# A change to a kernel

A Trainium2 kernel in raw Bass. Each change is traced through the code before it is run; then its result is given, and at the end why.

## The inputs

From the reference program:

~~~python
kernel_name = 'mk_gnn_preln_d2_gnn_r8_3f8e70'
~~~

The reference program's inputs, by name, type and shape:

~~~text
x: float32 [12500, 64]
src: int32 [212500]
dst: int32 [212500]
edge_attr_64: float32 [212500, 64]
L0_gnn_Wl: float32 [3, 64, 64]
L0_gnn_Wr: float32 [3, 64, 64]
L0_gnn_b: float32 [3, 64]
L1_gnn_W0: float32 [128, 64]
L1_gnn_b0: float32 [64]
L1_gnn_W1: float32 [64, 64]
L1_gnn_b1: float32 [64]
L1_gnn_W2: float32 [64, 64]
L1_gnn_b2: float32 [64]
~~~

## The kernel

This version passes the check below. Parts that the changes do not touch are left out, as marked.

~~~python
from contextlib import ExitStack
import concourse.bass as bass
from concourse import mybir
F32 = mybir.dt.float32
F16 = mybir.dt.float16
BF16 = mybir.dt.bfloat16
F8 = mybir.dt.float8e4
F8E5 = mybir.dt.float8e5
I32 = mybir.dt.int32
U8 = mybir.dt.uint8
U16 = mybir.dt.uint16
ALU = mybir.AluOpType
ACT = mybir.ActivationFunctionType
AX = mybir.AxisListType
N = 12500
E = 212500
D = 64
LAYERS = 3
EPS = 1e-5
GP = 125
GT = N // GP
GE = E // GP
P = 128
LO = 125
HI = N // LO
G = 5
NB = 26
DB = 375
BLOCK = DB + LO
SUBS = BLOCK // LO
SKEW = 3
DENSE = NB * DB
TILES_D = DENSE // LO
TILES_S = HI - TILES_D
NG = N // G
NT = NG // LO
DG = DB // G
HI2 = HI // 2
HALF = HI2 * G
COLS = HALF + G
NO_COL = 510
WORDS = HI2 * DB
# ... lines 43 to 47 left out
W = TRI * PER_GROUP
C_WORDS = 63
L_WORDS = 32
ONE_E5 = 0x3C
BYTE_STEP = 0x20
PS_SLOTS = 2
ROW = 425
ROWS = E // ROW
ROW_SLOTS = 13
HEADS = 4
# ... lines 58 to 63 stand in the diff
MAX_H = 60000.0
CHUNKS = 5
CHUNK = HI // CHUNKS
CHUNK_WORDS = WORDS // CHUNKS
SR = 17
NS = E // (LO * SR)
SPAN = 152
S_WORDS = SPAN // 4
SE_WORDS = N + SPAN
GC = TILES_S + 1
FIRST_S = NS - GC
SP_FIRST = DENSE - 2 * LO
SP_COLS = N - SP_FIRST + SPAN
# ... lines 77 to 82 left out
assert HEADS * LO * ROW == E and NO_COL % G == 0 and NT * LO * G == N and PARTS[-1][1] * LO >= NB * DG
assert all(h % CHUNK != CHUNK - 1 and h < HI - 1 for h in PACED)
assert LO * SR * NS == E and TILES_S == NB - 1 - SKEW and ROW * ROWS == E
def dense_path(nc, x, src, dst, attr, Wl, Wr, b, W0, b0, W1, b1, W2, b2, out, verdict, used, kept):
    with ExitStack() as ctx:
        def sb(name, shape, dt=F32, stack=ctx):
            return stack.enter_context(nc.sbuf_tensor(name, shape, dt))
        def pb(name, shape, dt=F32, stack=ctx):
            return stack.enter_context(nc.psum_tensor(name, shape, dt))
        def sem(name, stack=ctx):
            used.append(stack.enter_context(nc.semaphore(name)))
            return used[-1]
        def pool_dma_sem(name):
            return kept.enter_context(nc.semaphore(name))
        matrix = nc.dram_tensor("matrix", (NB, P, WORDS), U16).ap()
# ... lines 98 to 103 stand in the diff
        low = sb("low", [P, NG], F16)
        col = sb("col", [P, NG], F16)
        rel_word = sb("rel_word", [LO, NS * SR], U16)
        rel_value = sb("rel_value", [LO, NS * SR], BF16)
        base_i = sb("base_i", [1, NS], I32)
        base_sp = sb("base_sp", [1, GC], I32)
        gidx = sb("gidx", [P, GC * SR], I32)
        ident = sb("ident", [P, P])
        wl = sb("wl", [P, LAYERS, D])
        wr = sb("wr", [D + 1, LAYERS, D])
        w0a = sb("w0a", [P, D])
        w0v = sb("w0v", [D, D])
        w1 = sb("w1", [D, D])
        w2 = sb("w2", [D, D])
        b01 = sb("b01", [D, 2])
        b2_bc = sb("b2_bc", [LO, D])
        flags = sb("flags", [P, 4])
        ps_build = [pb(f"ps_build{i}", [P, 2, 512]) for i in range(PS_SLOTS)]
        ps_S = [pb(f"ps_S{i}", [P, 512]) for i in range(2)]
# ... lines 123 to 128 stand in the diff
        with ExitStack() as part:
            def psb(name, shape, dt=F32):
# ... lines 131 to 137 stand in the diff
            lim = lim_all[0:LO, :]
            ones = psb("ones", [1, P])
# ... lines 140 to 145 stand in the diff
            row_i = psb("row_i", [LO, NT], I32)
            begin_f = psb("begin_f", [LO, NT])
            begin_i = psb("begin_i", [LO, NT], I32)
            rows_all = psb("rows", [P, ROW_SLOTS, ROW], I32)
            rows = rows_all[0:LO, :, :]
# ... lines 151 to 157 stand in the diff
            off_T = lim_all[:, :].bitcast(BF16)
# ... lines 159 to 166 stand in the diff
                :, EQ_SLOTS * NG // 2:EQ_SLOTS * NG // 2 + HT_SLOTS // 2 * BLOCK].rearrange("p (s c) -> p s c", c=BLOCK)
            hT_sb = [a[:, k, :] for a in (hT_own, hT_more) for k in range(HT_SLOTS // 2)]
            prep_sems = []
            def ps(name):
                prep_sems.append(sem("p_" + name, part))
                return prep_sems[-1]
            ld_x, ld_heads, ld_w = ps("ld_x"), ps("ld_heads"), ps("ld_w")
            heads_f_ok, under_ok, heads_ps, row_ok, begin_ok, c_ok = (
# ... lines 175 to 193 stand in the diff
            @block.sync
# ... lines 195 to 216 stand in the diff
                for t in range(NB):
# ... lines 218 to 232 stand in the diff
            @block.gpsimd
            def _(pool):
                nc.gpsimd.iota(lim, pattern=[[G, NG]], base=0, channel_multiplier=0).then_inc(limits_ok, 1)
# ... lines 236 to 241 stand in the diff
                nc.gpsimd.memset(ident[:, :], 0.0).then_inc(pool_step, 1)
                nc.gpsimd.memset(flags[:, :], 0.0).then_inc(constants, 1)
# ... lines 244 to 341 stand in the diff
                def step(ins):
                    count[0] += 1
                    ins.then_inc(dve_step, 1)
                    dve.wait_ge(dve_step, count[0])
# ... lines 346 to 410 stand in the diff
                                        turn[:, 0, 0:LATE_TURNS].unsqueeze(2).broadcast_to((1, LATE_TURNS, LATE)), ALU.is_lt).then_inc(dve_step, 1)
                nc.vector.tensor_scalar(below[0:1, nl:nl + FIRST_S], base_f[:, 0:FIRST_S], float(DENSE - SPAN), None, ALU.is_gt).then_inc(dve_step, 1)
                nc.vector.tensor_tensor(below[0:1, nl + FIRST_S:nl + NS], base_f[:, FIRST_S:NS], turn[:, 1, 0:GC], ALU.is_lt).then_inc(dve_step, 1)
                nc.vector.tensor_scalar(base_f[:, FIRST_S:NS], base_f[:, FIRST_S:NS], -float(SP_FIRST), 0.0, ALU.add, ALU.max).then_inc(dve_step, 1)
                count[0] += 4
                dve.wait_ge(dve_step, count[0])
# ... lines 417 to 453 stand in the diff
        def counts(a, q):
            row = a[0:LO, (q // 2) * DB:(q // 2 + 1) * DB].bitcast(F8)
            return row.rearrange("p (w b) -> p w b", b=2)[:, :, q % 2]
        def tile_of(q):
            return q // 2 + HI2 * (q % 2)
        rcb = sb("rcb", [P, BLOCK])
        hT_in = sb("hT_in", [D + 1, BLOCK])
        h_rows = sb("h_rows", [LO, SUBS, D])
        scaled = sb("scaled", [P, BLOCK])
        hT_out = hT_in[0:D, :]
        halves = sb("halves", [LO, SUBS, 2 * D], F16)
        big = sb("big", [LO, SUBS, D])
        top = sb("top", [LO, 2])
        S_sp = sb("S_sp", [P, SP_COLS])
        ramp_s = sb("ramp_s", [LO, SR, S_WORDS], U16)
        here_s = sb("here_s", [LO, SR, S_WORDS], U16)
        onehot_s = sb("onehot_s", [P, 3, SR, S_WORDS], I32)
        chunk_in = [[sem(f"chunk_in{l}_{c}") for c in range(CHUNKS)] for l in range(1, LAYERS)]
        def load_chunk(sp, l, t, c):
            at = slice(c * CHUNK_WORDS, (c + 1) * CHUNK_WORDS)
            sp.dma_start(A0[:, at], matrix[bass.ds(t, 1), :, at].rearrange("o p c -> (o p) c")).then_inc(chunk_in[l - 1][c], 16)
        def hold(eng, turns, sem_, value, *more):
# ... lines 476 to 503 left out
        def gather_pool(pool, nd, l, G2, pace):
            nc.gpsimd.memset(S_sp[:, :], 0.0).then_inc(nd.gzero, 1)
            for g in range(GC):
                if g >= 2:
                    pool.wait_ge(nd.gsummed, g - 1)
                for r in range(SR):
                    if r >= 1:
                        pool.wait_ge(*pace(g, r))
                    nc.gpsimd.indirect_dma_start(
                        out=G2[g % 2][:, 2 * D * r:2 * D * (r + 1)], out_offset=None, in_=h_tab[l][:, :],
                        in_offset=bass.IndirectOffsetOnAxis(ap=gidx[:, SR * g + r:SR * g + r + 1], axis=0)).then_inc(nd.gath[g % 2], 16)
# ... lines 515 to 626 left out
        with ExitStack() as part:
# ... lines 628 to 639 left out
            byte_of, word_i, shift, base, value = (
# ... lines 641 to 679 left out
            def _(sp):
                def body(m, par):
                    i = m * 2 + par
                    if does(i, 1):
                        hold(sp, sp_turns, act_evacuated, i * (UNITS - BATCHES))
                        hold(sp, sp_turns, dve_evacuated, i * BATCHES)
                        for c in range(CHUNKS):
                            at = slice(c * CHUNK_WORDS, (c + 1) * CHUNK_WORDS)
                            sp.dma_start(matrix[bass.ds(i - 1, 1), :, at].rearrange("o p c -> (o p) c"),
                                         A[1 - par][:, at]).then_inc(a_stored[1 - par], 16)
# ... lines 690 to 692 left out
                        node_sp_store(sp, nd, 0, i - 2)
                    if does(i, 1):
                        node_sp_load_turned(sp, nd, 0, i - 1)
                    if fixed(i) and i == NB:
                        sp.wait_ge(a_stored[0], 16 * CHUNKS * (NB // 2))
# ... lines 698 to 703 stand in the diff
            @block.gpsimd
            def _(pool):
                nc.gpsimd.iota(ramp[:, :, :], pattern=[[0, W], [1, C_WORDS]], base=0, channel_multiplier=0).then_inc(ramp_ok, 1)
# ... lines 707 to 712 stand in the diff
            @block.tensor
            def _(pe):
                pe.wait_ge(ramp_ok, 5)
                def body(m, par):
                    i = m * 2 + par
# ... lines 718 to 749 left out
            def _(act):
# ... lines 751 to 768 left out
            def _(dve):
# ... lines 770 to 773 left out
                    def step(ins, k):
                        ins.then_inc(code_step, 1)
                        dve.wait_ge(code_step, i * 8 + k)
# ... lines 777 to 842 left out
        SE = A1S[:, :]
# ... lines 844 to 1229 left out
def general_path(nc, x, src, dst, attr, Wl, Wr, b, W0, b0, W1, b1, W2, b2, out):
    with ExitStack() as ctx:
        def sb(name, shape, dt=F32):
            return ctx.enter_context(nc.sbuf_tensor("g_" + name, shape, dt))
        def pb(name, shape, dt=F32):
            return ctx.enter_context(nc.psum_tensor("g_" + name, shape, dt))
        def sem(name):
            return ctx.enter_context(nc.semaphore("g_" + name))
# ... lines 1238 to 1240 left out
        X = sb("X", [GP, GT, D])
        H = sb("H", [GP, GT, D])
        S = sb("S", [GP, GT, D + 1])
        rcnt = sb("rcnt", [GP, GT])
        stat = sb("stat", [GP, 2, GT])
        src_i = sb("src_i", [GP, GE], I32)
        dst_i = sb("dst_i", [GP, GE], I32)
        ident = sb("ident", [GP, GP])
        earlier = sb("earlier", [GP, GP])
# ... lines 1250 to 1264 left out
        w1 = sb("w1", [D, D])
        w2 = sb("w2", [D, D])
        bias = sb("bias", [GP, LAYERS + 1, D])
# ... lines 1268 to 1391 left out
                        def step(ins, k):
                            ins.then_inc(dve_step, 1)
                            dve.wait_ge(dve_step, 6 * j + k)
# ... lines 1395 to 1461 left out
                        def step(ins, k):
                            ins.then_inc(dve_step, 1)
                            dve.wait_ge(dve_step, 3 * t + 2 + k)
# ... lines 1465 to 1538 left out
~~~

## The check

Each version is built for the chip and then run in the instruction-level simulator with its race detector on. The run must end, and the outputs must be finite and agree with the reference within bounds. A version can fail by a data race, a semaphore race, a deadlock, NaN or inf, wrong values, a read of memory that it has not written, or a refusal by the build. The simulator fills memory that was never written with NaN and refuses most reads of bytes that still belong to an earlier tile.

## Change 1, to the kernel above

~~~diff
--- before.py
+++ after.py
@@ -58,6 +58,13 @@
 EQ_SLOTS = 3
 HT_SLOTS = 6
 PARTS = ((0, 8), (8, 12), (12, 16))
+LANDS = ((0, 8), (8, 16), (16, 20))
+BEGINS = ((0, 10), (10, 16), (16, 20))
+HEAD_PARTS = ((0, 8), (8, 20))
+TURNED = (13, 20)
+FLAT = E // LO
+VALUE_BITS = 0x4270
+VALUE_STEP = 10
 COUNT_MAX = 15.5
 A_SCALE = 512.0
 LOW_SCALE = 2048.0
@@ -98,6 +105,7 @@
         h_T = [nc.dram_tensor(f"h_T{i}", (D, NB * BLOCK), F32).ap() for i in range(LAYERS)]
         rcnt_d = nc.dram_tensor("rcnt_d", (1, NB * BLOCK), F32).ap()
         rcnt_n = nc.dram_tensor("rcnt_n", (1, N), F32).ap()
+        packed = nc.dram_tensor("packed", (E,), I32).ap()
         h_tab = [nc.dram_tensor(f"h_tab{i}", (N, 2 * D), F16).ap() for i in range(LAYERS)]
         H_all = [sb(f"H{i}", [P, HI, 2 * D], F16) for i in range(2)]
         H = [h[0:LO, :, :] for h in H_all]
@@ -123,6 +131,7 @@
         ps_mix = pb("ps_mix", [P, 512])
         ps_turn = pb("ps_turn", [P, 512])
         constants = sem("constants")
+        tab_stored, cnt_stored = sem("tab_stored"), sem("cnt_stored")
         sp_turns, act_turns, pe_turns, pool_turns = sem("sp_turns"), sem("act_turns"), sem("pe_turns"), sem("pool_turns")
         def by_tile(a):
             return a.rearrange("(h p) d -> p h d", p=LO)
@@ -131,7 +140,7 @@
                 return sb("p_" + name, shape, dt, part)
             X = psb("X", [LO, HI, D])
             Y = psb("Y", [LO, HI, D])
-            stat = psb("stat", [LO, 3, HI])
+            bias_c = psb("bias_c", [P, 4])
             heads_i = psb("heads_i", [LO, HEADS], I32)
             heads_f = psb("heads_f", [LO, HEADS])
             lim_all = psb("lim", [P, NG], U16)
@@ -140,6 +149,7 @@
             ones_h = psb("ones_h", [P, 1], BF16)
             limit_i = psb("limit_i", [LO, NT], I32)
             limit = psb("limit", [LO, NT])
+            limit_no = psb("limit_no", [LO, NT])
             turn_i = psb("turn_i", [1, 2, NB], I32)
             turn = psb("turn", [1, 2, NB])
             row_f = psb("row_f", [LO, NT])
@@ -151,7 +161,12 @@
             below = psb("below", [LO, 512])
             work = psb("work", [P, 3, NT, P])
             ws_f, off, hi_f = (work[0:LO, k, :, :] for k in range(3))
-            ws, wd = ws_f.bitcast(I32), off.bitcast(I32)
+            window = ws_f.bitcast(I32)
+            halfwords = window.rearrange("p t e -> p (t e)").bitcast(U16).rearrange("p (t e k) -> p t e k", t=NT, k=2)
+            w_src, w_dst = halfwords[:, :, :, 0], halfwords[:, :, :, 1]
+            staged = H_all[1][0:LO, :, :].rearrange("p h d -> p (h d)").bitcast(I32)
+            src_c, dst_c, pair = (staged[:, FLAT * k:FLAT * (k + 1)] for k in range(3))
+            pair_halves = pair.bitcast(U16).rearrange("p (c k) -> p c k", k=2)
             under = [work[0:LO, k, :, :].rearrange("p t e -> p (t e)").bitcast(BF16)[:, q * NG:(q + 1) * NG]
                      for k in (0, 2) for q in range(2)]
             ok = X[:, 0:2 * NT, :].rearrange("p h d -> p (h d)").rearrange("p (t e) -> p t e", t=NT)
@@ -159,8 +174,9 @@
             equal = rows_all[:, :, :].rearrange("p s c -> p (s c)").bitcast(BF16)[:, 0:EQ_SLOTS * NG].rearrange(
                 "p (s c) -> p s c", s=EQ_SLOTS)
             rel_i = psb("rel_i", [LO, NS, SR], I32)
+            rel_n = rel_i[:, :, :].rearrange("p s r -> p (s r)")
+            rel_half = rel_n.bitcast(U16).rearrange("p (c k) -> p c k", k=2)[:, :, 0]
             base_f = psb("base_f", [1, NS])
-            Y2 = X[:, :, :].rearrange("p h d -> p (h d)")
             cnt = psb("cnt", [LO, NT, G])
             hT_own = psb("hT_own", [D, HT_SLOTS // 2, BLOCK])
             hT_more = rows_all[0:D, :, :].rearrange("p s c -> p (s c)").bitcast(F32)[
@@ -175,19 +191,22 @@
                 ps("heads_f_ok"), ps("under_ok"), ps("heads_ps"), ps("row_ok"), ps("begin_ok"), ps("c_ok"))
             row_in = [pool_dma_sem(f"p_row_in{i}") for i in range(ROW_SLOTS)]
             row_used, limits_ok = ps("row_used"), ps("limits_ok")
-            dst_in, src_in = pool_dma_sem("p_dst_in"), [pool_dma_sem(f"p_src_in{i}") for i in range(len(PARTS))]
-            idx_turned, idx_copied, dve_step, act_step = ps("idx_turned"), ps("idx_copied"), ps("dve_step"), ps("act_step")
+            pk_in = [pool_dma_sem(f"p_pk_in{i}") for i in range(len(LANDS))]
+            ld_dst, ld_src, paired, pk_stored = ps("ld_dst"), ps("ld_src"), ps("paired"), ps("pk_stored")
+            idx_turned, idx_copied, dve_step = ps("idx_turned"), ps("idx_copied"), ps("dve_step")
             varied, rooted, normed, h_turned, h_copied = (
                 ps("varied"), ps("rooted"), ps("normed"), ps("h_turned"), ps("h_copied"))
             h_stored = [ps(f"h_stored{i}") for i in range(HT_SLOTS)]
-            squared, centred, cnt_ok, cnt_stored, pool_step, halved = (
-                ps("squared"), ps("centred"), ps("cnt_ok"), ps("cnt_stored"), ps("pool_step"), ps("halved"))
+            squared, centred, cnt_ok, pool_step, halved = (
+                ps("squared"), ps("centred"), ps("cnt_ok"), ps("pool_step"), ps("halved"))
+            tiles_ok, apart, biases = ps("tiles_ok"), ps("apart"), ps("biases")
             off_ok, off_turned, off_copied, equal_ok, counted_ok = (
                 ps("off_ok"), ps("off_turned"), ps("off_copied"), ps("equal_ok"), ps("counted_ok"))
             ld_gidx, gidx_zero, rows_h = ps("ld_gidx"), ps("gidx_zero"), ps("rows_h")
             ld_rel, base_f_ok, base_ps = ps("ld_rel"), ps("base_f_ok"), ps("base_ps")
             ps_off = [ps_build[i][:, 1, :] for i in range(2)]
             ps_cnt = ps_turn[0:LO, 128:128 + NT * G]
+            mean, spread = ps_turn[0:LO, 256:256 + HI], ps_turn[0:LO, 384:384 + HI]
             block = part.enter_context(nc.Block())
             def fours(first, last):
                 return [(t, min(t + 4, last)) for t in range(first, last, 4)]
@@ -195,22 +214,13 @@
             def _(sp):
                 sp.dma_start(heads_i[:, :], dst.rearrange("(p k c) -> p k c", k=HEADS, c=ROW)[:, :, 0],
                              allow_slow_non_contiguous=True).then_inc(ld_heads, 16)
-                sp.dma_start(X[:, :, :], by_tile(x)).then_inc(ld_x, 16)
+                sp.dma_start(dst_c, dst.rearrange("(p c) -> p c", p=LO)).then_inc(ld_dst, 16)
+                sp.dma_start(X[:, 0:HI2, :], by_tile(x)[:, 0:HI2, :]).then_inc(ld_x, 16)
+                sp.wait_ge(paired, 2)
+                sp.dma_start(packed.rearrange("(p c) -> p c", p=LO), pair).then_inc(pk_stored, 16)
                 sp.dma_start(base_i[:, :], dst.rearrange("(o s c) -> o s c", o=1, c=LO * SR)[:, :, 0],
                              allow_slow_non_contiguous=True).then_inc(ld_rel, 16)
                 sp.dma_start(rel_i[:, :, :], dst.rearrange("(s p r) -> p s r", p=LO, r=SR)).then_inc(ld_rel, 16)
-                sp.dma_start(wl[0:D, :, :], Wl.rearrange("l i o -> i l o")).then_inc(ld_w, 16)
-                sp.dma_start(wl[D:P, :, :], Wl.rearrange("l i o -> i l o")).then_inc(ld_w, 16)
-                sp.dma_start(wr[0:D, :, :], Wr.rearrange("l i o -> i l o")).then_inc(ld_w, 16)
-                sp.dma_start(wr[D:D + 1, :, :], b.unsqueeze(0)).then_inc(ld_w, 16)
-                sp.dma_start(w0a[0:D, :], W0[0:D, :]).then_inc(ld_w, 16)
-                sp.dma_start(w0a[D:P, :], W0[0:D, :]).then_inc(ld_w, 16)
-                sp.dma_start(w0v[:, :], W0[D:2 * D, :]).then_inc(ld_w, 16)
-                sp.dma_start(w1[:, :], W1).then_inc(ld_w, 16)
-                sp.dma_start(w2[:, :], W2).then_inc(ld_w, 16)
-                sp.dma_start(b01[:, 0:1], b0.unsqueeze(1)).then_inc(ld_w, 16)
-                sp.dma_start(b01[:, 1:2], b1.unsqueeze(1)).then_inc(ld_w, 16)
-                sp.dma_start(b2_bc[:, :], b2.unsqueeze(0).broadcast_to((LO, D))).then_inc(ld_w, 16)
                 sp.wait_ge(gidx_zero, 1)
                 sp.dma_start(gidx[0:LO, :].rearrange("p (s r) -> p s r", r=SR),
                              src.rearrange("(s p r) -> p s r", p=LO, r=SR)[:, FIRST_S:NS, :]).then_inc(ld_gidx, 16)
@@ -218,15 +228,14 @@
                     sp.wait_ge(h_copied, t + 1)
                     sp.dma_start(h_T[0][:, BLOCK * t:BLOCK * (t + 1)], hT_sb[t % HT_SLOTS]).then_inc(h_stored[t % HT_SLOTS], 16)
                 sp.wait_ge(rows_h, 1)
-                sp.dma_start(h_tab[0].rearrange("(h p) d -> p h d", p=LO), H[0][:, :, :]).then_inc(ld_gidx, 16)
+                sp.dma_start(h_tab[0].rearrange("(h p) d -> p h d", p=LO), H[0][:, :, :]).then_inc(tab_stored, 16)
                 sp.wait_ge(cnt_ok, 1)
                 sp.dma_start(rcnt_n.rearrange("o (t p f) -> (o p) t f", p=LO, f=G), cnt[:, :, :]).then_inc(cnt_stored, 16)
                 sp.wait_ge(cnt_stored, 16)
                 blocks = rcnt_d.rearrange("o (b c) -> (o b) c", c=BLOCK)
                 sp.dma_start(blocks[:, 0:DB], rcnt_n[:, 0:DENSE].rearrange("o (b c) -> (o b) c", c=DB)).then_inc(cnt_stored, 16)
                 sp.dma_start(blocks[SKEW:NB - 1, DB:BLOCK], rcnt_n[:, DENSE:N].rearrange("o (b c) -> (o b) c", c=LO)).then_inc(cnt_stored, 16)
-                sp.wait_ge(cnt_stored, 48)
-                sp.wait_ge(ld_gidx, 32)
+                sp.wait_ge(ld_gidx, 16)
                 for k in range(HT_SLOTS):
                     sp.wait_ge(h_stored[k], 16 * len(range(k, NB, HT_SLOTS)))
                 sp.wait_ge(ld_w, 16 * 12)
@@ -236,6 +245,8 @@
                 nc.gpsimd.iota(limit_i[:, :], pattern=[[LO * G, NT]], base=0, channel_multiplier=G).then_inc(limits_ok, 1)
                 nc.gpsimd.iota(turn_i[:, 0, :], pattern=[[DB, NB]], base=0, channel_multiplier=0).then_inc(limits_ok, 1)
                 nc.gpsimd.iota(turn_i[:, 1, :], pattern=[[LO, NB]], base=SP_FIRST, channel_multiplier=0).then_inc(limits_ok, 1)
+                for k, value in enumerate((float(NO_COL), -float(LO // 2), float(NO_COL - G // 2), -float(LO // 2) / LO)):
+                    nc.gpsimd.memset(bias_c[:, k:k + 1], value).then_inc(biases, 1)
                 nc.gpsimd.memset(ones_h[:, :], 1.0).then_inc(constants, 1)
                 nc.gpsimd.memset(ones[:, :], 1.0).then_inc(constants, 1)
                 nc.gpsimd.memset(gidx[:, :], 0).then_inc(gidx_zero, 1)
@@ -244,98 +255,144 @@
                 pool.wait_ge(pool_step, 1)
                 nc.gpsimd.affine_select(out=ident[:, :], in_=ident[:, :], compare_op=ALU.not_equal, fill=1.0,
                                         base=0, pattern=[[-1, P]], channel_multiplier=1).then_inc(constants, 1)
-                pool.wait_ge(row_ok, 1)
-                for t in range(NT):
-                    if t >= ROW_SLOTS:
-                        pool.wait_ge(row_used, t - ROW_SLOTS + 1)
-                    nc.gpsimd.indirect_dma_start(
-                        out=rows[:, t % ROW_SLOTS, :], out_offset=None, in_=dst.rearrange("(r c) -> r c", c=ROW),
-                        in_offset=bass.IndirectOffsetOnAxis(ap=row_i[:, t:t + 1], axis=0)).then_inc(row_in[t % ROW_SLOTS], 16)
-                pool.wait_ge(begin_ok, 1)
-                for t in range(NT):
-                    nc.gpsimd.indirect_dma_start(
-                        out=wd[:, t, :], out_offset=None, in_=dst.unsqueeze(1),
-                        in_offset=bass.IndirectOffsetOnAxis(ap=begin_i[:, t:t + 1], axis=0)).then_inc(dst_in, 16)
-                for k, (first, last) in enumerate(PARTS):
+                for k, (first, last) in enumerate(HEAD_PARTS):
+                    pool.wait_ge(row_ok, k + 1)
                     for t in range(first, last):
+                        if t >= ROW_SLOTS:
+                            pool.wait_ge(row_used, t - ROW_SLOTS + 1)
                         nc.gpsimd.indirect_dma_start(
-                            out=ws[:, t, :], out_offset=None, in_=src.unsqueeze(1),
-                            in_offset=bass.IndirectOffsetOnAxis(ap=begin_i[:, t:t + 1], axis=0)).then_inc(src_in[k], 16)
-                pool.wait_ge(dst_in, 16 * NT)
-                for k, (first, last) in enumerate(PARTS):
-                    pool.wait_ge(src_in[k], 16 * (last - first))
+                            out=rows[:, t % ROW_SLOTS, :], out_offset=None, in_=dst.rearrange("(r c) -> r c", c=ROW),
+                            in_offset=bass.IndirectOffsetOnAxis(ap=row_i[:, t:t + 1], axis=0)).then_inc(row_in[t % ROW_SLOTS], 16)
+                pool.wait_ge(pk_stored, 16)
+                for k, (first, last) in enumerate(BEGINS):
+                    pool.wait_ge(begin_ok, k + 1)
+                    for t in range(first, last):
+                        part_ = [t < end for _, end in LANDS].index(True)
+                        nc.gpsimd.indirect_dma_start(
+                            out=window[:, t, :], out_offset=None, in_=packed.unsqueeze(1),
+                            in_offset=bass.IndirectOffsetOnAxis(ap=begin_i[:, t:t + 1], axis=0)).then_inc(pk_in[part_], 16)
+                for k, (first, last) in enumerate(LANDS):
+                    pool.wait_ge(pk_in[k], 16 * (last - first))
             @block.tensor
             def _(pe):
                 pe.wait_ge(constants, 4)
                 pe.wait_ge(under_ok, HEADS)
-                for t in range(NT):
-                    for k in range(HEADS):
-                        last = nc.tensor.matmul(ps_turn[0:LO, t:t + 1], under[k][:, LO * t:LO * (t + 1)], ones_h[0:LO, :],
-                                                start=k == 0, stop=k == HEADS - 1)
-                last.then_inc(heads_ps, 1)
+                for part_ in HEAD_PARTS:
+                    for t in range(*part_):
+                        for k in range(HEADS):
+                            last = nc.tensor.matmul(ps_turn[0:LO, t:t + 1], under[k][:, LO * t:LO * (t + 1)], ones_h[0:LO, :],
+                                                    start=k == 0, stop=k == HEADS - 1)
+                    last.then_inc(heads_ps, 1)
                 pe.wait_ge(base_f_ok, 1)
                 nc.tensor.matmul(ps_mix[0:LO, 0:NS], ones[:, 0:LO], base_f[:, :], start=True, stop=True).then_inc(base_ps, 1)
-                pe.wait_ge(normed, 1)
-                for t in range(NB):
-                    if t >= 2:
-                        pe.wait_ge(h_copied, t - 1)
-                    tiles = [3 * t, 3 * t + 1, 3 * t + 2, t - SKEW + TILES_D if SKEW <= t < NB - 1 else 0]
-                    for k in range(SUBS):
-                        last = nc.tensor.transpose(ps_build[t % 2][0:D, 0, LO * k:LO * (k + 1)], Y[:, tiles[k], :], ident[0:LO, 0:LO])
-                    last.then_inc(h_turned, 1)
-                pe.wait_ge(off_ok, 1)
-                for n, (first, last_) in enumerate(fours(0, NT)):
-                    if n >= 2:
-                        pe.wait_ge(off_copied, n - 1)
+                def turn_h(first, last_):
                     for t in range(first, last_):
-                        last = nc.tensor.transpose(ps_off[n % 2][:, LO * (t - first):LO * (t - first + 1)], off[:, t, :],
-                                                   ident[0:LO, 0:LO])
-                    last.then_inc(off_turned, 1)
-                n = 0
-                for k, part_ in enumerate(PARTS):
-                    if k == 1:
-                        for f in range(G):
-                            pe.wait_ge(equal_ok, f + 1)
-                            for t in range(NT):
-                                last = nc.tensor.matmul(ps_cnt[:, NT * f + t:NT * f + t + 1], equal[:, f % EQ_SLOTS, LO * t:LO * (t + 1)],
-                                                        ones_h[:, :], start=True, stop=True)
-                            last.then_inc(counted_ok, 1)
+                        if t >= 2:
+                            pe.wait_ge(h_copied, t - 1)
+                        tiles = [3 * t, 3 * t + 1, 3 * t + 2, t - SKEW + TILES_D if SKEW <= t < NB - 1 else 0]
+                        for k in range(SUBS):
+                            last = nc.tensor.transpose(ps_build[t % 2][0:D, 0, LO * k:LO * (k + 1)], Y[:, tiles[k], :], ident[0:LO, 0:LO])
+                        last.then_inc(h_turned, 1)
+                def turn_off():
+                    for n, (first, last_) in enumerate(fours(0, NT)):
+                        pe.wait_ge(off_ok, [last_ <= end for _, end in LANDS].index(True) + 1)
+                        if n >= 2:
+                            pe.wait_ge(off_copied, n - 1)
+                        for t in range(first, last_):
+                            last = nc.tensor.transpose(ps_off[n % 2][:, LO * (t - first):LO * (t - first + 1)], off[:, t, :],
+                                                       ident[0:LO, 0:LO])
+                        last.then_inc(off_turned, 1)
+                def turn_source(k):
                     pe.wait_ge(c_ok, k + 1)
-                    for first, last_ in fours(*part_):
-                        if n >= 1:
-                            pe.wait_ge(idx_copied, n)
+                    for first, last_ in fours(*PARTS[k]):
+                        if first:
+                            pe.wait_ge(idx_copied, first // 4)
                         for t in range(first, last_):
                             at = slice(LO * (t - first), LO * (t - first + 1))
                             nc.tensor.transpose(ps_S[0][:, at], ws_f[:, t, :], ident[0:LO, 0:LO])
                             last = nc.tensor.transpose(ps_S[1][:, at], hi_f[:, t, :], ident[0:LO, 0:LO])
                         last.then_inc(idx_turned, 1)
-                        n += 1
+                def count(first, last_):
+                    for f in range(first, last_):
+                        pe.wait_ge(equal_ok, f + 1)
+                        for t in range(NT):
+                            last = nc.tensor.matmul(ps_cnt[:, NT * f + t:NT * f + t + 1], equal[:, f % EQ_SLOTS, LO * t:LO * (t + 1)],
+                                                    ones_h[:, :], start=True, stop=True)
+                        last.then_inc(counted_ok, 1)
+                pe.wait_ge(normed, 1)
+                turn_h(0, TURNED[0])
+                turn_off()
+                turn_h(TURNED[0], TURNED[1])
+                turn_source(0)
+                turn_h(TURNED[1], NB)
+                count(0, EQ_SLOTS)
+                turn_source(1)
+                count(EQ_SLOTS, G)
+                turn_source(2)
             @block.scalar
             def _(act):
+                act.dma_start(src_c, src.rearrange("(p c) -> p c", p=LO)).then_inc(ld_src, 16)
+                act.dma_start(X[:, HI2:HI, :], by_tile(x)[:, HI2:HI, :]).then_inc(ld_x, 16)
+                act.dma_start(wl[0:D, :, :], Wl.rearrange("l i o -> i l o")).then_inc(ld_w, 16)
+                act.dma_start(wl[D:P, :, :], Wl.rearrange("l i o -> i l o")).then_inc(ld_w, 16)
+                act.dma_start(wr[0:D, :, :], Wr.rearrange("l i o -> i l o")).then_inc(ld_w, 16)
+                act.dma_start(wr[D:D + 1, :, :], b.unsqueeze(0)).then_inc(ld_w, 16)
+                act.dma_start(w0a[0:D, :], W0[0:D, :]).then_inc(ld_w, 16)
+                act.dma_start(w0a[D:P, :], W0[0:D, :]).then_inc(ld_w, 16)
+                act.dma_start(w0v[:, :], W0[D:2 * D, :]).then_inc(ld_w, 16)
+                act.dma_start(w1[:, :], W1).then_inc(ld_w, 16)
+                act.dma_start(w2[:, :], W2).then_inc(ld_w, 16)
+                act.dma_start(b01[:, 0:1], b0.unsqueeze(1)).then_inc(ld_w, 16)
+                act.dma_start(b01[:, 1:2], b1.unsqueeze(1)).then_inc(ld_w, 16)
+                act.dma_start(b2_bc[:, :], b2.unsqueeze(0).broadcast_to((LO, D))).then_inc(ld_w, 16)
+                act.wait_ge(ld_dst, 16)
+                nc.scalar.copy(pair_halves[:, :, 1], dst_c).then_inc(paired, 1)
+                act.wait_ge(ld_src, 16)
+                nc.scalar.copy(pair_halves[:, :, 0], src_c).then_inc(paired, 1)
+                act.wait_ge(biases, 4)
                 act.wait_ge(centred, 1)
                 nc.scalar.activation(X[:, :, :], Y[:, :, :], ACT.Square).then_inc(squared, 1)
                 act.wait_ge(varied, 1)
-                nc.scalar.activation(stat[:, 1, :], stat[:, 1, :], ACT.Sqrt).then_inc(rooted, 1)
+                nc.scalar.activation(spread, spread, ACT.Sqrt).then_inc(rooted, 1)
                 act.wait_ge(normed, 1)
-                nc.scalar.activation(H[0][:, :, 0:D], Y[:, :, :], ACT.Relu, scale=1.0 / LOW_SCALE).then_inc(act_step, 1)
-                act.wait_ge(act_step, 1)
-                nc.scalar.activation(X[:, :, :], H[0][:, :, 0:D], ACT.Copy, scale=LOW_SCALE).then_inc(halved, 1)
-                for t in range(NB):
-                    act.wait_ge(h_turned, t + 1)
-                    if t >= HT_SLOTS:
-                        act.wait_ge(h_stored[t % HT_SLOTS], 16 * (t // HT_SLOTS))
-                    nc.scalar.activation(hT_sb[t % HT_SLOTS], ps_build[t % 2][0:D, 0, 0:BLOCK], ACT.Relu,
-                                         scale=1.0 / LOW_SCALE).then_inc(h_copied, 1)
+                nc.scalar.activation(H[0][:, :, 0:D], Y[:, :, :], ACT.Copy, scale=1.0 / LOW_SCALE).then_inc(halved, 1)
+                def tiles(k):
+                    at = slice(*LANDS[k])
+                    act.wait_ge(pk_in[k], 16 * (LANDS[k][1] - LANDS[k][0]))
+                    nc.scalar.activation(hi_f[:, at, :], w_src[:, at, :], ACT.Identity, scale=1.0 / LO,
+                                         bias=bias_c[0:LO, 3:4]).then_inc(tiles_ok, 1)
+                def distances(k):
+                    at = slice(*LANDS[k])
+                    act.wait_ge(off_ok, k + 1)
+                    nc.scalar.activation(ok[:, at, :], off[:, at, :], ACT.Abs, bias=bias_c[0:LO, 2:3]).then_inc(apart, 1)
+                def copy_h(first, last):
+                    for t in range(first, last):
+                        act.wait_ge(h_turned, t + 1)
+                        if t >= HT_SLOTS:
+                            act.wait_ge(h_stored[t % HT_SLOTS], 16 * (t // HT_SLOTS))
+                        nc.scalar.activation(hT_sb[t % HT_SLOTS], ps_build[t % 2][0:D, 0, 0:BLOCK], ACT.Copy,
+                                             scale=1.0 / LOW_SCALE).then_inc(h_copied, 1)
+                def copy_source(k):
+                    for first, last in fours(*PARTS[k]):
+                        act.wait_ge(idx_turned, first // 4 + 1)
+                        nc.scalar.activation(low[:, LO * first:LO * last], ps_S[0][:, 0:LO * (last - first)], ACT.Identity,
+                                             bias=bias_c[:, 1:2])
+                        nc.scalar.activation(col[:, LO * first:LO * last], ps_S[1][:, 0:LO * (last - first)], ACT.Identity,
+                                             bias=bias_c[:, 0:1]).then_inc(idx_copied, 1)
+                tiles(0)
+                tiles(1)
+                copy_h(0, TURNED[0])
+                distances(0)
+                distances(1)
                 for n, (first, last) in enumerate(fours(0, NT)):
                     act.wait_ge(off_turned, n + 1)
-                    nc.scalar.copy(off_T[:, LO * first:LO * last], ps_off[n % 2][:, 0:LO * (last - first)]).then_inc(off_copied, 1)
-                n = 0
-                for part_ in PARTS:
-                    for first, last in fours(*part_):
-                        n += 1
-                        act.wait_ge(idx_turned, n)
-                        nc.scalar.copy(low[:, LO * first:LO * last], ps_S[0][:, 0:LO * (last - first)])
-                        nc.scalar.copy(col[:, LO * first:LO * last], ps_S[1][:, 0:LO * (last - first)]).then_inc(idx_copied, 1)
+                    nc.scalar.activation(off_T[:, LO * first:LO * last], ps_off[n % 2][:, 0:LO * (last - first)], ACT.Identity,
+                                         bias=bias_c[:, 0:1]).then_inc(off_copied, 1)
+                copy_h(TURNED[0], TURNED[1])
+                copy_source(0)
+                copy_h(TURNED[1], NB)
+                copy_source(1)
+                copy_source(2)
             @block.vector
             def _(dve):
                 count = [0]
@@ -346,65 +403,64 @@
                 dve.wait_ge(limits_ok, 4)
                 nc.vector.tensor_copy(limit[:, :], limit_i[:, :]).then_inc(dve_step, 1)
                 nc.vector.tensor_copy(turn[:, :, :], turn_i[:, :, :]).then_inc(dve_step, 1)
-                count[0] += 2
+                nc.vector.tensor_scalar(limit_no[:, :], limit_i[:, :], float(NO_COL), None, ALU.add).then_inc(dve_step, 1)
+                count[0] += 3
                 dve.wait_ge(ld_heads, 16)
                 nc.vector.tensor_copy(heads_f[:, :], heads_i[:, :]).then_inc(heads_f_ok, 1)
                 dve.wait_ge(heads_f_ok, 1)
                 for k in range(HEADS):
                     nc.vector.tensor_scalar(under[k], lim, heads_f[:, k:k + 1], None,
                                             ALU.is_gt).then_inc(under_ok, 1)
-                dve.wait_ge(heads_ps, 1)
-                step(nc.vector.tensor_scalar(row_f[:, :], ps_turn[0:LO, 0:NT], -1.0, 0.0, ALU.add, ALU.max))
-                nc.vector.tensor_copy(row_i[:, :], row_f[:, :]).then_inc(row_ok, 1)
-                for t in range(NT):
-                    dve.wait_ge(row_in[t % ROW_SLOTS], 16 * (t // ROW_SLOTS + 1))
-                    nc.vector.tensor_scalar(below[:, 0:ROW], rows[:, t % ROW_SLOTS, :], limit[:, t:t + 1], 0.0, ALU.is_lt, ALU.add,
-                                            accum_out=begin_f[:, t:t + 1]).then_inc(row_used, 1)
-                    dve.wait_ge(row_used, t + 1)
-                step(nc.vector.scalar_tensor_tensor(begin_f[:, :], row_f[:, :], float(ROW), begin_f[:, :], ALU.mult, ALU.add))
-                step(nc.vector.tensor_scalar(begin_f[:, :], begin_f[:, :], float(E - P), None, ALU.min))
-                nc.vector.tensor_copy(begin_i[:, :], begin_f[:, :]).then_inc(begin_ok, 1)
-                dve.wait_ge(ld_x, 16)
-                m = stat[:, 0, :]
-                step(nc.vector.tensor_reduce(m, X[:, :, :], AX.X, ALU.add))
-                step(nc.vector.tensor_scalar(m, m, 1.0 / D, None, ALU.mult))
-                nc.vector.tensor_tensor(Y[:, :, :], X[:, :, :], m.unsqueeze(2).broadcast_to((LO, HI, D)),
+                for k, part_ in enumerate(HEAD_PARTS):
+                    at = slice(*part_)
+                    dve.wait_ge(heads_ps, k + 1)
+                    step(nc.vector.tensor_scalar(row_f[:, at], ps_turn[0:LO, at], -1.0, 0.0, ALU.add, ALU.max))
+                    nc.vector.tensor_copy(row_i[:, at], row_f[:, at]).then_inc(row_ok, 1)
+                def search(first, last):
+                    for t in range(first, last):
+                        dve.wait_ge(row_in[t % ROW_SLOTS], 16 * (t // ROW_SLOTS + 1))
+                        nc.vector.tensor_scalar(below[:, 0:ROW], rows[:, t % ROW_SLOTS, :], limit[:, t:t + 1], 0.0, ALU.is_lt, ALU.add,
+                                                accum_out=begin_f[:, t:t + 1]).then_inc(row_used, 1)
+                        dve.wait_ge(row_used, t + 1)
+                def begins(first, last):
+                    at = slice(first, last)
+                    step(nc.vector.scalar_tensor_tensor(begin_f[:, at], row_f[:, at], float(ROW), begin_f[:, at], ALU.mult, ALU.add))
+                    step(nc.vector.tensor_scalar(begin_f[:, at], begin_f[:, at], float(E - P), None, ALU.min))
+                    nc.vector.tensor_copy(begin_i[:, at], begin_f[:, at]).then_inc(begin_ok, 1)
+                search(0, 6)
+                dve.wait_ge(ld_x, 32)
+                step(nc.vector.tensor_reduce(mean, X[:, :, :], AX.X, ALU.add))
+                search(6, 10)
+                begins(*BEGINS[0])
+                step(nc.vector.tensor_scalar(mean, mean, 1.0 / D, None, ALU.mult))
+                nc.vector.tensor_tensor(Y[:, :, :], X[:, :, :], mean.unsqueeze(2).broadcast_to((LO, HI, D)),
                                         ALU.subtract).then_inc(centred, 1)
+                search(*BEGINS[1])
+                begins(*BEGINS[1])
+                search(*BEGINS[2])
+                begins(*BEGINS[2])
                 dve.wait_ge(squared, 1)
-                v = stat[:, 1, :]
-                step(nc.vector.tensor_reduce(v, X[:, :, :], AX.X, ALU.add))
-                nc.vector.tensor_scalar(v, v, 1.0 / D, EPS, ALU.mult, ALU.add).then_inc(varied, 1)
-                dve.wait_ge(rooted, 1)
-                step(nc.vector.reciprocal(v, v))
-                step(nc.vector.tensor_scalar(v, v, LOW_SCALE, None, ALU.mult))
-                nc.vector.tensor_tensor(Y[:, :, :], Y[:, :, :], v.unsqueeze(2).broadcast_to((LO, HI, D)), ALU.mult).then_inc(normed, 1)
+                step(nc.vector.tensor_reduce(spread, X[:, :, :], AX.X, ALU.add))
+                nc.vector.tensor_scalar(spread, spread, 1.0 / D, EPS, ALU.mult, ALU.add).then_inc(varied, 1)
                 dve.wait_ge(ld_rel, 32)
                 nc.vector.tensor_copy(base_f[:, :], base_i[:, :]).then_inc(base_f_ok, 1)
-                dve.wait_ge(ld_w, 16 * 12)
-                step(nc.vector.tensor_scalar(wl[0:D, :, :], wl[0:D, :, :], A_SCALE, None, ALU.mult))
-                step(nc.vector.tensor_scalar(wl[D:P, :, :], wl[D:P, :, :], A_SCALE / LOW_SCALE, None, ALU.mult))
-                step(nc.vector.tensor_scalar(w0a[D:P, :], w0a[D:P, :], 1.0 / LOW_SCALE, None, ALU.mult))
-                dve.wait_ge(halved, 1)
-                step(nc.vector.scalar_tensor_tensor(H[0][:, :, D:2 * D], Y[:, :, :], 0.0, X[:, :, :], ALU.max, ALU.subtract))
-                dve.sem_inc(rows_h, 1)
-                rel_f = Y2[:, NS * SR:2 * NS * SR]
-                rel3 = rel_f.rearrange("p (s r) -> p s r", r=SR)
-                step(nc.vector.tensor_copy(rel3, rel_i[:, :, :]))
+                dve.wait_ge(rooted, 1)
+                step(nc.vector.reciprocal(spread, spread))
+                step(nc.vector.tensor_scalar(spread, spread, LOW_SCALE, None, ALU.mult))
+                dve.wait_ge(centred, 1)
+                nc.vector.scalar_tensor_tensor(Y[:, :, :], Y[:, :, :], 0.0, spread.unsqueeze(2).broadcast_to((LO, HI, D)),
+                                               ALU.max, ALU.mult).then_inc(normed, 1)
                 dve.wait_ge(base_ps, 1)
-                step(nc.vector.tensor_tensor(rel3, rel3, ps_mix[0:LO, 0:NS].unsqueeze(2).broadcast_to((LO, NS, SR)), ALU.subtract))
-                in_span = Y2[:, 0:NS * SR]
-                rel_n = rel_i[:, :, :].rearrange("p s r -> p (s r)")
-                rel_m = Y2[:, 2 * NS * SR:3 * NS * SR].bitcast(I32)
-                step(nc.vector.tensor_copy(rel_n, rel_f))
-                step(nc.vector.tensor_scalar(rel_m, rel_n, 2, None, ALU.logical_shift_right))
-                step(nc.vector.tensor_copy(rel_word[:, :], rel_m))
-                step(nc.vector.tensor_scalar(rel_n, rel_n, 3, 3, ALU.bitwise_and, ALU.logical_shift_left))
-                step(nc.vector.memset(rel_m, ONE_E5))
-                step(nc.vector.tensor_tensor(rel_m, rel_m, rel_n, ALU.logical_shift_left))
-                step(nc.vector.tensor_copy(rel_value[:, :], rel_m))
-                step(nc.vector.tensor_scalar(in_span, rel_f, 0.0, None, ALU.is_ge))
-                step(nc.vector.scalar_tensor_tensor(in_span, rel_f, SPAN - 0.5, in_span, ALU.is_lt, ALU.mult))
-                step(nc.vector.tensor_reduce(flags[0:LO, 1:2], in_span, AX.X, ALU.add))
+                step(nc.vector.tensor_tensor(rel_i[:, :, :], rel_i[:, :, :], ps_mix[0:LO, 0:NS].unsqueeze(2).broadcast_to((LO, NS, SR)),
+                                             ALU.subtract))
+                nc.vector.tensor_scalar(rel_word[:, :], rel_half, 2, None, ALU.logical_shift_right).then_inc(dve_step, 1)
+                nc.vector.tensor_scalar(rel_value[:, :].bitcast(U16), rel_half, 3, VALUE_STEP, ALU.bitwise_and,
+                                        ALU.logical_shift_left).then_inc(dve_step, 1)
+                count[0] += 2
+                dve.wait_ge(dve_step, count[0])
+                step(nc.vector.tensor_scalar(rel_value[:, :].bitcast(U16), rel_value[:, :].bitcast(U16), VALUE_BITS, None, ALU.bitwise_or))
+                step(nc.vector.tensor_scalar(rel_n.bitcast(F32), rel_half, SPAN - 0.5, 0.0, ALU.is_lt, ALU.add,
+                                             accum_out=flags[0:LO, 1:2]))
                 wrong, nl = row_f[0:1, 0:1], LATE * LATE_TURNS
                 nc.vector.tensor_tensor(below[0:1, 0:nl].rearrange("p (t k) -> p t k", k=LATE),
                                         base_f[:, FIRST_E - NS + EARLY_ALL:FIRST_E].rearrange("p (t k) -> p t k", k=LATE),
@@ -417,37 +473,47 @@
                 step(nc.vector.tensor_scalar(base_sp[:, :], base_f[:, FIRST_S:NS], float(SP_COLS - SPAN), None, ALU.min))
                 step(nc.vector.tensor_reduce(wrong, below[0:1, 0:nl + NS], AX.X, ALU.max))
                 step(nc.vector.tensor_scalar(flags[0:1, 3:4], wrong, 2.0 * MAX_H, None, ALU.mult))
-                dve.wait_ge(dst_in, 16 * NT)
-                step(nc.vector.tensor_copy(off, wd))
-                step(nc.vector.tensor_tensor(off, off, limit[:, :].unsqueeze(2).broadcast_to((LO, NT, P)), ALU.subtract))
-                dve.sem_inc(off_ok, 1)
-                step(nc.vector.tensor_scalar(ok, off, 0.0, None, ALU.is_ge))
-                step(nc.vector.scalar_tensor_tensor(ok, off, G - 0.5, ok, ALU.is_lt, ALU.mult))
-                step(nc.vector.scalar_tensor_tensor(ok, off, -float(NO_COL), ok, ALU.add, ALU.mult))
+                dve.wait_ge(halved, 1)
+                nc.vector.scalar_tensor_tensor(H[0][:, :, D:2 * D], H[0][:, :, 0:D], -LOW_SCALE, Y[:, :, :], ALU.mult,
+                                               ALU.add).then_inc(rows_h, 1)
+                for k, (first, last) in enumerate(LANDS):
+                    at = slice(first, last)
+                    dve.wait_ge(pk_in[k], 16 * (last - first))
+                    nc.vector.tensor_tensor(off[:, at, :], w_dst[:, at, :], limit_no[:, at].unsqueeze(2).broadcast_to((LO, last - first, P)),
+                                            ALU.subtract).then_inc(off_ok, 1)
                 magic = 1.5 * 2.0 ** 23
-                shifted = NO_COL // G
                 def source(k, first, last):
                     at = slice(first, last)
-                    dve.wait_ge(src_in[k], 16 * (last - first))
-                    step(nc.vector.tensor_scalar(ws_f[:, at, :], ws[:, at, :], float(shifted * LO - LO // 2), None, ALU.add))
-                    step(nc.vector.tensor_scalar(hi_f[:, at, :], ws_f[:, at, :], 1.0 / LO, magic, ALU.mult, ALU.add))
-                    step(nc.vector.tensor_scalar(hi_f[:, at, :], hi_f[:, at, :], magic, None, ALU.subtract))
-                    step(nc.vector.scalar_tensor_tensor(ws_f[:, at, :], hi_f[:, at, :], -float(LO), ws_f[:, at, :], ALU.mult, ALU.add))
+                    land = [last <= end for _, end in LANDS].index(True)
+                    dve.wait_ge(tiles_ok, land + 1)
+                    step(nc.vector.tensor_scalar(hi_f[:, at, :], hi_f[:, at, :], magic, magic, ALU.add, ALU.subtract))
+                    nc.vector.scalar_tensor_tensor(ws_f[:, at, :], hi_f[:, at, :], -float(LO), w_src[:, at, :], ALU.mult, ALU.add).then_inc(dve_step, 1)
+                    dve.wait_ge(apart, land + 1)
+                    nc.vector.scalar_tensor_tensor(ok[:, at, :], ok[:, at, :], G / 2, off[:, at, :], ALU.is_lt, ALU.mult).then_inc(dve_step, 1)
+                    count[0] += 2
+                    dve.wait_ge(dve_step, count[0])
                     nc.vector.scalar_tensor_tensor(hi_f[:, at, :], hi_f[:, at, :], float(G), ok[:, at, :], ALU.mult, ALU.add).then_inc(c_ok, 1)
+                def equals(first, last):
+                    for f in range(first, last):
+                        if f >= EQ_SLOTS:
+                            dve.wait_ge(counted_ok, f - EQ_SLOTS + 1)
+                        nc.vector.tensor_scalar(equal[:, f % EQ_SLOTS, :], off_T, float(f), None, ALU.is_equal).then_inc(equal_ok, 1)
                 source(0, *PARTS[0])
                 dve.wait_ge(off_copied, len(fours(0, NT)))
-                for f in range(G):
-                    if f == EQ_SLOTS:
-                        source(1, *PARTS[1])
-                    if f >= EQ_SLOTS:
-                        dve.wait_ge(counted_ok, f - EQ_SLOTS + 1)
-                    nc.vector.tensor_scalar(equal[:, f % EQ_SLOTS, :], off_T, float(f), None, ALU.is_equal).then_inc(equal_ok, 1)
+                equals(0, EQ_SLOTS)
+                source(1, *PARTS[1])
+                equals(EQ_SLOTS, G)
+                source(2, *PARTS[2])
+                dve.wait_ge(ld_w, 16 * 12)
+                nc.vector.tensor_scalar(wl[0:D, :, :], wl[0:D, :, :], A_SCALE, None, ALU.mult).then_inc(dve_step, 1)
+                nc.vector.tensor_scalar(wl[D:P, :, :], wl[D:P, :, :], A_SCALE / LOW_SCALE, None, ALU.mult).then_inc(dve_step, 1)
+                nc.vector.tensor_scalar(w0a[D:P, :], w0a[D:P, :], 1.0 / LOW_SCALE, None, ALU.mult).then_inc(dve_step, 1)
+                count[0] += 3
                 dve.wait_ge(counted_ok, G)
+                dve.wait_ge(dve_step, count[0])
                 step(nc.vector.tensor_reduce(flags[0:LO, 0:1], ps_cnt, AX.X, ALU.add))
                 step(nc.vector.tensor_scalar(cnt[:, :, :].rearrange("p t f -> p f t"), ps_cnt.rearrange("p (f t) -> p f t", f=G), 1.0, None, ALU.max))
                 nc.vector.reciprocal(cnt[:, :, :], cnt[:, :, :]).then_inc(cnt_ok, 1)
-                for k in range(2, len(PARTS)):
-                    source(k, *PARTS[k])
         A0 = sb("A0", [P, WORDS + DB + 1], U16)
         A1S = sb("A1S", [P, SE_WORDS])
         A1 = A1S[:, :].bitcast(U16)
@@ -698,6 +764,7 @@
                         sp.wait_ge(nd.summed, NB - 1)
                         for c in range(CHUNKS):
                             load_chunk(sp, 1, 0, c)
+                sp.wait_ge(cnt_stored, 48)
                 turns(sp, body)
                 sp.wait_ge(a_stored[1], 16 * CHUNKS * (NB // 2))
                 node_sp_all_stored(sp, nd)
@@ -707,6 +774,7 @@
                 nc.gpsimd.iota(ramp_s[:, :, :], pattern=[[0, SR], [1, S_WORDS]], base=0, channel_multiplier=0).then_inc(ramp_ok, 1)
                 nc.gpsimd.memset(onehot_c[:, :, :, C_WORDS:C_WORDS + 1], ONE_E5).then_inc(ramp_ok, 1)
                 nc.gpsimd.memset(base[:, 1, :], ONE_E5).then_inc(ramp_ok, 1)
+                pool.wait_ge(tab_stored, 16)
                 gather_pool(pool, nd, 0, G2, lambda g, r: (built, g * UNITS + r * UNITS // SR))
                 for s_ in prep_sems:
                     pool.sem_clear(s_)
~~~

### Trace

1. The diff, hunk by hunk.
- Constants: LANDS, BEGINS, HEAD_PARTS, TURNED, FLAT = 1700, VALUE_BITS, VALUE_STEP.
- DRAM `packed` is added; `tab_stored` and `cnt_stored` move to the outer stack.
- `stat` goes; `bias_c` and `limit_no` come.
- `window`, `w_src`, `w_dst` alias `work[0]`; `src_c`, `dst_c`, `pair` alias `H_all[1]`; `rel_half` aliases `rel_i`.
- Semaphores: `pk_in`, `ld_dst`, `ld_src`, `paired`, `pk_stored`, `tiles_ok`, `apart`, `biases`. `mean` and `spread` go into `ps_turn`.
- SP: staging and packed store; weight loads move to ACT; end waits shrink.
- Pool: gathers in parts, one packed gather.
- PE: head counts in two parts, reordered transposes.
- ACT: pair copies, biased activations. DVE: split search, new normalisation, rel and source arithmetic.
- Next block: SP waits `cnt_stored` 48, Pool waits `tab_stored` 16.

2. Staging. `H_all[1]` has 100*128 F16 = 6400 words per partition; three pieces of 1700 end at 5100. ACT waits `ld_dst` 16 and `ld_src` 16 before its two copies; SP waits `paired` 2 before `packed`; Pool waits `pk_stored` 16 before gathering. Halfword 0 is src, halfword 1 is dst, and `w_src`/`w_dst` use the same indices. Ids below 12500 fit U16. Closed.

3. Gathers. HEAD_PARTS gives 8 then 12 tiles. For t = 13 Pool waits `row_used` 1, for t = 19 it waits 7. DVE's `search(0, 6)` gives 6, then `ld_x` 32, then `search(6, 10)` gives 10, so t = 19 is released. `begins` runs over 10, 6 and 4 tiles. Tiles 8 and 9 are issued with the first begin part but increment `pk_in[1]`, which waits for 16*8 = 128. All counts are full counts.

4. `work` aliases. `under` lies in `work` k = 0 and 2. Could a gather overwrite it while PE reads? `begin_ok` follows `heads_ps` 2, which follows PE's last read. `source` writes `ws_f` over `w_src` and `w_dst`: ACT's read is finished by `tiles_ok`, and DVE's own `w_dst` read precedes a `step` wait. Closed.

5. Source arithmetic. `off` = dst - limit - 510; bias 508 gives |dst - limit - 2|, below 2.5 for 0 to 4. `ok` is then dst - limit - 510 or 0, and `col` adds 510: hi*5 + rel inside, at least 510 outside. `off_T` adds 510 back. `hi` rounds (src - 62)/125 through `magic`; `low` is src - 125*hi - 62. These equal the old values, which carried 102 groups of 5 = 510. The parts (0,8), (8,12), (12,16) fall in lands 0, 1, 1, so `tiles` and `distances` for two lands suffice.

6. Rel arithmetic. 60.0 in BF16 is 0x4270; a factor of 256 adds 8 to the exponent, a shift of 10 in the bits. Bits 10 and 11 of 0x4270 are clear, so the OR adds. A negative difference reads as at least 53037 in the low half and fails `SPAN - 0.5`. The in-place F32 output follows the waits for both earlier readers. Closed.

7. Normalisation. Y becomes max(Y,0)*spread, with spread positive. H's low half is Y - 2048*high, the same residue. ACT's `halved` follows `normed`, DVE's residue follows `halved`, SP's store follows `rows_h`. `ok` overwrites X after `off_ok`, past the last reduction of X.

8. Deadlock. PE: turns 0..12, off, turns 13..19, source 0, turns 20..25, count 0..2, source 1, count 3..4, source 2. ACT: tiles, copies 0..12, distances, off copies, copies 13..19, source 0, copies 20..25, sources 1 and 2. DVE: `off_ok` three times, source 0, equals 0..2, source 1, equals 3..4 (waits `counted_ok` 1 and 2), source 2. `turn_source` at first = 8 waits `idx_copied` 2, given by part 0. SP stores each `hT` as copied. No cycle.

9. Biases: four increments, ACT waits 4. `constants` still reaches 4. Removed waits: the table store is met by Pool's `tab_stored` 16 before `gather_pool`, the count stores by SP's `cnt_stored` 48 before `turns`. Readers in left-out lines cannot be traced. New SBUF (16 + 80 bytes) is less than the 1200 of `stat`.

10. `ps_turn`, one 2 KiB bank: head counts at columns 0..19, `ps_cnt` at 128..227, `mean` at 256..355, `spread` at 384..483. DVE writes `mean` only after `heads_ps` 2; ACT's root of `spread` lies between `varied` and `rooted`, while DVE touches only `base_i` and `base_f`. The later counts follow `equal_ok`, hence `normed`. Those uses are ordered.

11. Is the first head part ordered against the second? PE runs `for part_ in HEAD_PARTS:` and ends each with `last.then_inc(heads_ps, 1)`. After part 0 (32 matmuls) it goes on at once with 48 matmuls into `ps_turn[0:LO, 8:20]`; nothing waits for DVE. DVE does `dve.wait_ge(heads_ps, k + 1)`, for k = 0 value 1, then reads `ps_turn[0:LO, at]` with at = 0..7. The columns are disjoint, so the bytes do not race. The bank and all four quadrants are the same.

12. The Trainium skill's page on PSUM states that a TensorE write and a VectorE read on one bank and quadrant collide also at disjoint columns, that the hardware does not arbitrate, and that readers mostly get wrong data; it asks for guards by bank and quadrant. Before the change one `heads_ps` came after all 80 matmuls, so this pair was ordered. Now the DVE read is released exactly as PE begins 48 more writes. `row_ok` is awaited by Pool, not PE, and PE's next wait, `base_f_ok`, comes after part 1. The window stays open.

13. Weighing. Arithmetic, aliases, counts and queue orders close. What remains is the unordered PE write against the DVE read in the `ps_turn` bank during the split head count, early in the kernel and on practically any schedule. It counts if the detector works by bank; if it compares only bytes, the version would pass. The forecast is a PSUM bank conflict, with real doubt over the detector's granularity.

Verdict before the run: it fails with a data race (chance of passing: 45 in 100).

### Result

The version failed with a data race.

~~~text
PsumBankConflict: PSUM bank conflict (core 0): DVE READ(ps_turn) and the earlier PE WRITE(ps_turn) both use PSUM bank 7, partitions 0-31, and nothing orders them: the earlier instruction is PE instruction #51 and engine DVE is only synchronized with PE instructions through #32.
Prior Instruction I-337 :  PE Matmult out=[dt.float32@ps_turn_set+12:[[512, 125], [1, 1]]] in=[dt.bfloat16@p_ones_h_set:[[1, 125], [1, 1]], dt.bfloat16@p_work_set+11740:[[15360, 125], [1, 125]]] start_tensor_calc=False stop_tensor_calc=False tile_size=(128, 128) tile_position=(0, 0) 
Current Instruction I-812 : DVE TensorScalarPtr wait:S[p_heads_ps]>=1 out=[dt.float32@p_row_f_set:[[20, 125], [1, 8]]] in=[dt.float32@ps_turn_set:[[512, 125], [1, 8]], -1, 0] op0=AluOpType.add reverse0=False op1=AluOpType.max reverse1=False apply_transpose=False is_tensor_scalar_addr=False is_scalar_tensor_tensor=False is_tensor_tensor_scan=False negate_second_output=False  update:S[p_dve_step]++1
~~~

## Trying a fix

Steps 11 and 12 found this fault. PE #51 is the third matmul for t = 12, hence `ps_turn+12`; #32 ends part 0, which DVE's `p_heads_ps` >= 1 covers. PE must await `row_ok` 1, which follows DVE's read, before starting part 1.

~~~diff
--- before.py
+++ after.py
@@ -278,5 +278,7 @@
                 pe.wait_ge(constants, 4)
                 pe.wait_ge(under_ok, HEADS)
-                for part_ in HEAD_PARTS:
+                for n, part_ in enumerate(HEAD_PARTS):
+                    if n >= 1:
+                        pe.wait_ge(row_ok, n)
                     for t in range(*part_):
                         for k in range(HEADS):
~~~

`row_ok` 1 follows the awaited `ps_turn` read, so all 48 later matmuls come after it. DVE needs only `heads_ps` 1 to give it, so no cycle arises, and the second `row_ok` increment is ordered after PE's wait through `heads_ps` 2. The split head search stays. The other printed uses of this bank are ordered. Remaining doubt lies in faults that this early stop hid, likely at the stores now awaited in the next block. Chance of passing: 76 in 100.

The patched version passed the check.

The run confirms that ordering part 1 behind `row_ok` 1 removes the conflict, and the check found no second fault; the patched version was not run on a chip. The patch cures the fault. The "must await" in the text before the patch is too strong: an idle second bank for part 1 would also part the pair. Given up is part 1's overlap with DVE's read and its copy to `row_i`. The forecast's "likely" next-block stores were a guess at left-out lines.

## Why change 1 failed

Two engines that use one PSUM bank and quadrant need an order between them, even at disjoint columns. The rule comes from the message and from the Trainium skill's PSUM page: a TensorE write and a VectorE read that meet there raise an error, and the reader mostly gets wrong data. Before the change a single `heads_ps` increment after all 80 matmuls protected the read. A chip would likely be harmed too (not run).

The trace in hindsight. Steps 11 and 12 decided it and hold. The message settles the doubt in step 13 about granularity: the checker compares bank and partitions. One detail of step 1 is wrong and does not bear on the verdict: `tab_stored` does not move to the outer stack but is new, since the table store incremented `ld_gidx` before; only `cnt_stored` moves. Step 9 left readers in omitted lines untraced; the patched version passed with them. The trace named no second fault, and the run showed none.

To carry over. When a one-shot PSUM result is split so that a reader starts after the first part, check whether the writer's later parts still target the same bank and quadrant, even at other columns; if they do, order them against the read or move them to another bank.
